# A change to a kernel

A Trainium2 kernel in raw Bass. Each change is traced through the code before it is run; then its result is given, and at the end why.

## The inputs

The reference program's inputs, by name, type and shape:

~~~text
x: float32 [32, 56, 256]
ctx_2048: float32 [32, 1500, 256]
g_xattn: float32 [1]
g_ffn: float32 [1]
L0_xattn_Wq: float32 [256, 256]
L0_xattn_Wk: float32 [256, 256]
L0_xattn_Wv: float32 [256, 256]
L0_ffn_W_gate: float32 [16, 256]
L0_ffn_W_qkv: float32 [768, 256]
~~~

## The kernel

This version passes the check below. Parts that the changes do not touch are left out, as marked.

~~~python
from contextlib import ExitStack
import concourse.bass as bass
from concourse import mybir
F32 = mybir.dt.float32
F32R = mybir.dt.float32r
F16 = mybir.dt.float16
BF16 = mybir.dt.bfloat16
ALU = mybir.AluOpType
ACT = mybir.ActivationFunctionType
AX = mybir.AxisListType
P = 128
B, N, D = 32, 56, 256
M = 1500
H, DH = 32, 8
FH, FD = 16, 16
TILES = 12
MT = M // TILES
PAIRS = B // 2
HALF = 64
IC = D // P
G = 8
HQ = H // 4
SLOTS = ((0, 3), (3, 3), (6, 2))
VW = DH + 1
PAIR_TILES = 2 * TILES
AHEAD_P, AHEAD_T = 3, 5
SEL_W = 4 * VW
SEL_XC = (HQ - 1) * SEL_W
VB = 6
LN_EPS, RMS_EPS = 1e-5, 1e-6
MASKED = -3.0e38
def gated_attention_kernel(nc, x, ctx_in, g_xattn, g_ffn, wq, wk, wv, w_gate, w_qkv, out):
    with ExitStack() as stack:
        def sb(name, shape, dt=F32):
            return stack.enter_context(nc.sbuf_tensor(name, shape, dt))
        def psum(name, shape):
            return stack.enter_context(nc.psum_tensor(name, shape, F32))
        def sem(name):
            return stack.enter_context(nc.semaphore(name))
        S = psum("S", [P, 4, 512])
        PV = psum("PV", [P, 512])
        Y = psum("Y", [P, 512])
        XC = psum("XC", [P, 512])
        XK = psum("XK", [P, 512])
        x_ctx = XC[:, 0:256].rearrange("p (c m) -> p c m", c=IC)
        x_key = XK[:, 0:256].bitcast(F16).rearrange("p (c m) -> p c m", c=4)
        ident = sb("ident", [P, P])
        ident16 = sb("ident16", [P, P], F16)
# ... lines 49 to 53 left out
        gates = sb("gates", [P, 2])
        tg = sb("tg", [P, 2])
        wn_kv = sb("wn_kv", [P, 2, 2, D])
        wn_q = sb("wn_q", [P, 2, D])
        wn_qkv = sb("wn_qkv", [P, 6, D])
        wn_g = sb("wn_g", [FH, D])
        w_hi = sb("w_hi", [P, IC, 2, H, DH], F32R)
        w_lo = sb("w_lo", [P, IC, 2, H, DH], F32R)
        wq_t = sb("wq_t", [P, IC, D])
        wqkv_t = sb("wqkv_t", [P, IC, 3 * D])
        wg_t = sb("wg_t", [P, IC, FH])
        xs = sb("xs", [P, PAIRS + 1, D])
        q_t = sb("q_t", [P, G, PAIRS + 1, P], F16)
        CH = 4
        stats = sb("stats", [P, 2, PAIRS + 1, 6])
        mv = sb("mv", [P, 2, PAIRS, 2])
        ve = sb("ve", [P, 2, PAIRS])
        vln = sb("vln", [P, 2, PAIRS])
        rst = sb("rst", [P, 2, PAIRS])
        nt = sb("nt", [P, CH * H])
        xn = sb("xn", [P, CH, D])
        xn_t = sb("xn_t", [P, CH, IC, P])
        q_sb = sb("q_sb", [P, 2, CH * H, DH])
        q_ms = sb("q_ms", [P, CH * H])
        q_ln = sb("q_ln", [P, CH * H])
        q_r = sb("q_r", [P, CH * H])
        q4 = sb("q4", [P, CH * G, 4, 32], F16)
        cx = sb("cx", [P, 2, TILES, D])
        cth = sb("cth", [P, 2, IC, P], F32R)
        ctl = sb("ctl", [P, 2, IC, P], F32R)
# ... lines 84 to 100 left out
        kt = sb("kt", [P, G, P], F16)
        q_bd = sb("q_bd", [P, 2, G, 4, N], F16)
        prob = sb("prob", [P, 2, H * N])
        q_sq = prob[:, 0, 0:CH * H * DH].rearrange("p (h d) -> p h d", d=DH)
        pvs = sb("pvs", [P, HQ * N])
        got = sb("got", [P, H * VW])
        rden = sb("rden", [P, H])
# ... lines 108 to 130 left out
        pt = sb("pt", [P, 8, P])
        ry = sb("ry", [P, FH])
        yo = sb("yo", [P, FH, FD])
        ld_kv, ld_w, ld_gates, ld_x, ld_pad = map(sem, ("ld_kv", "ld_w", "ld_gates", "ld_x", "ld_pad"))
        s_fill, s_id, s_const, s_wkv, s_wt, s_wc, s_tanh = map(sem, (
            "s_fill", "s_id", "s_const", "s_wkv", "s_wt", "s_wc", "s_tanh"))
        s_dc = sem("s_dc")
        ln_stat, ln_agg, ln_ve, ln_ln, ln_r0, ln_x = map(sem, (
            "ln_stat", "ln_agg", "ln_ve", "ln_ln", "ln_r0", "ln_x"))
        nw = sem("nw")
        q_tr, q_te, q_mm, q_cp, q_sqd, q_msd, q_lnd, q_r0, q_red, q_hat, q_hi, q_lo1, q_lo, q_t4, q_done = map(sem, (
            "q_tr", "q_te", "q_mm", "q_cp", "q_sqd", "q_msd", "q_lnd", "q_r0", "q_red", "q_hat", "q_hi", "q_lo1", "q_lo",
            "q_t4", "q_done"))
# ... lines 144 to 158 left out
            "f_gdif", "f_gexp", "f_kv", "f_rep", "f_t2", "f_kst", "f_ksb", "f_vsb", "f_att", "f_smax", "f_sdif",
            "f_exp"))
        f_t3, f_pt, f_y, f_ry, f_out, f_stored = map(sem, ("f_t3", "f_pt", "f_y", "f_ry", "f_out", "f_stored"))
        def ffn_steps(eng, step):
            for u in range(-4, 2):
                step(u, u)
            with eng.Fori(0, (PAIRS - 6) // 2) as i:
                U = eng.snap(i * 2)
                for u in (2, 3):
                    step(u, U + u)
            for u in range(PAIRS - 4, PAIRS):
                step(u, u)
        def is_tile(t):
            return 0 <= t < PAIRS
        def ffn_store(sp):
            with sp.Fori(0, PAIRS) as t:
                sp.wait_ge(f_out, t + 1)
                for j in range(2):
                    sp.dma_start(out[bass.ds(t * 2 + j, 1)].rearrange("o n d -> (o n) d"),
                                 xs[HALF * j:HALF * j + N, bass.ds(t + 1, 1)].rearrange("p o d -> p (o d)")
                                 ).then_inc(f_stored, 16)
            sp.wait_ge(f_stored, 16 * B)
        def ffn_gpsimd(pool):
            def build_k(T):
                pool.wait_ge(f_kst, T + 1)
# ... lines 184 to 190 left out
        def norm_estimate(act, which):
            act.wait_ge(ln_ve, which + 1)
            nc.scalar.activation(vln[:, which], ve[:, which], ACT.Ln).then_inc(ln_ln, 1)
            act.wait_ge(ln_ln, which + 1)
            nc.scalar.activation(rst[:, which], vln[:, which], ACT.Exp, scale=-0.5).then_inc(ln_r0, 1)
        def newton_step(dve, y, arg, tmp, base):
            nc.vector.tensor_tensor(tmp, y, y, ALU.mult).then_inc(nw, 1)
            dve.wait_ge(nw, base + 1)
            nc.vector.scalar_tensor_tensor(tmp, tmp, -0.5, arg, ALU.mult, ALU.mult).then_inc(nw, 1)
            dve.wait_ge(nw, base + 2)
            nc.vector.scalar_tensor_tensor(y, tmp, 1.5, y, ALU.add, ALU.mult).then_inc(nw, 1)
            dve.wait_ge(nw, base + 3)
        def layer_norm(dve, which, nw_base):
            for t in range(PAIRS):
                dve.wait_ge(ln_stat, which * (PAIRS + 1) + t + 1)
                nc.vector.bn_aggr(mv[:, which, t], stats[:, which, t + 1]).then_inc(ln_agg, 1)
            dve.wait_ge(ln_agg, (which + 1) * PAIRS)
            nc.vector.tensor_scalar(ve[:, which], mv[:, which, :, 1], LN_EPS, None, ALU.add).then_inc(ln_ve, 1)
            dve.wait_ge(ln_r0, which + 1)
            newton_step(dve, rst[:, which], ve[:, which], nt[:, 0:PAIRS], nw_base)
        def normed(dst, which, t):
            tile = bass.ds(t, 1)
            return nc.vector.tensor_scalar(
                dst, xs[:, bass.ds(t + 1, 1)].rearrange("p o d -> p (o d)"), mv[:, which, tile, 0], rst[:, which, tile],
                ALU.subtract, ALU.mult)
        def ffn_scalar(act):
            norm_estimate(act, 1)
            def gate_exp(T):
                act.wait_ge(f_gdif, T + 1)
                nc.scalar.activation(gexp[:], gdif[:], ACT.Exp, accum_out=gsum[:]).then_inc(f_gexp, 1)
# ... lines 221 to 238 left out
            def score_exp(T):
                act.wait_ge(f_sdif, T + 1)
                nc.scalar.activation(pr[:, :, 0:N], sdif[:], ACT.Exp, scale=FD ** -0.5).then_inc(f_exp, 1)
            def q_out(t, T):
                act.wait_ge(f_q, T + 1)
                nc.scalar.copy(qt2[:, t % 2], XK[:, 0:256].rearrange("p (c m) -> p c m", c=2)).then_inc(f_qt, 1)
            def step(u, U):
                if is_tile(u + 3):
                    x_out(U + 3)
                if is_tile(u):
                    probs_out(U)
                if is_tile(u + 2):
                    k_out(u + 2, U + 2)
                if is_tile(u + 1):
                    values(u + 1, U + 1)
                    score_exp(U + 1)
                if is_tile(u + 3):
                    q_out(u + 3, U + 3)
                    gate_exp(U + 3)
            ffn_steps(act, step)
        def ffn_vector(dve):
            layer_norm(dve, 1, 3 + 3 * CH)
            def row(T):
                return xs[:, bass.ds(T + 1, 1)].rearrange("p o d -> p (o d)")
            def gate(t, T):
                logits = XK[:, 256:256 + FH]
                dve.wait_ge(f_q, T + 1)
                dve.wait_ge(f_qt, T + 1)
                nc.vector.tensor_reduce(gmax[:], logits, AX.X, ALU.max).then_inc(f_gate, 1)
                dve.wait_ge(f_gate, T * 6 + 1)
                nc.vector.tensor_scalar(gdif[:], logits, gmax[:], None, ALU.subtract).then_inc(f_gdif, 1)
                nc.vector.scalar_tensor_tensor(gkey[:], logits, gmax[:], first[:], ALU.is_equal, ALU.mult
                                               ).then_inc(f_gate, 1)
                dve.wait_ge(f_gate, T * 6 + 2)
                nc.vector.tensor_reduce(gkmax[:], gkey[:], AX.X, ALU.max).then_inc(f_gate, 1)
                dve.wait_ge(f_gate, T * 6 + 3)
                nc.vector.tensor_scalar(pick[:], gkey[:], gkmax[:], None, ALU.is_equal).then_inc(f_gate, 1)
                dve.wait_ge(f_gate, T * 6 + 4)
                dve.wait_ge(f_proj, T + 1)
                nc.vector.tensor_tensor(kvm[:], Y[:].rearrange("p (e h d) -> p e h d", e=2, h=FH),
                                        pick[:].rearrange("p (e h o) -> p e h o", e=1, o=1)
                                        .broadcast_to((P, 2, FH, FD)), ALU.mult).then_inc(f_gate, 1)
                dve.wait_ge(f_gate, T * 6 + 5)
                nc.vector.tensor_reduce(kvs[:], kvm[:].rearrange("p e h d -> p e d h"), AX.X, ALU.add
# ... lines 283 to 313 left out
            def step(u, U):
                if is_tile(u + 1):
                    centre(u + 1, U + 1)
                if is_tile(u + 4):
                    if u + 4 > 0:
                        dve.wait_ge(f_t1, U + 4)
                    normed(xn2[:], 1, U + 4).then_inc(f_xn, 1)
                if is_tile(u + 3):
                    gate(u + 3, U + 3)
                if is_tile(u):
                    finish(U)
            ffn_steps(dve, step)
        def ffn_tensor(pe):
# ... lines 327 to 377 left out
            def weigh2(t, T):
                pe.wait_ge(f_pt, T + 1)
                pe.wait_ge(f_vsb, T + 1)
                if t > 0:
                    pe.wait_ge(f_out, T)
                for h in range(8):
                    for j in range(2):
                        tail = nc.tensor.matmul(
                            PV[HALF * j:HALF * j + HALF, h * 2 * (FD + 1):(h + 1) * 2 * (FD + 1)],
                            pt[:, h, HALF * j:HALF * j + HALF], vs_bd[:, t % 2, j].rearrange("p h d -> p (h d)"),
                            start=True, stop=True)
                tail.then_inc(f_y, 1)
            def step(u, U):
                if is_tile(u + 1):
                    score2(u + 1, U + 1)
                if is_tile(u + 3):
                    x_transpose(U + 3)
                if is_tile(u):
                    prob_transpose(u, U)
                if is_tile(u + 2):
                    k_transpose(u + 2, U + 2)
                if is_tile(u + 3):
                    project2(u + 3, U + 3)
                if is_tile(u):
                    weigh2(u, U)
            ffn_steps(pe, step)
        def batch_rows(par):
            return slice(HALF * par, HALF * par + N)
        block = stack.enter_context(nc.Block())
        @block.sync
        def _(sp):
            sp.dma_start(wn_kv[:, 0], wk.rearrange("(r p) i -> p r i", p=P)).then_inc(ld_kv, 16)
            sp.dma_start(wn_kv[:, 1], wv.rearrange("(r p) i -> p r i", p=P)).then_inc(ld_kv, 16)
            sp.dma_start(wn_q[:], wq.rearrange("(r p) i -> p r i", p=P)).then_inc(ld_w, 16)
            sp.dma_start(gates[:, 0:1], g_xattn.rearrange("(o a) -> o a", o=1).broadcast_to((P, 1))
                         ).then_inc(ld_gates, 16)
            sp.dma_start(gates[:, 1:2], g_ffn.rearrange("(o a) -> o a", o=1).broadcast_to((P, 1))
                         ).then_inc(ld_gates, 16)
            for j in range(2):
                batch = x.rearrange("(p j) n d -> j n p d", j=2)[j]
                sp.dma_start(xs[HALF * j:HALF * j + N, 1:PAIRS + 1], batch).then_inc(ld_x, 16)
                sp.dma_start(xs[HALF * j + N:HALF * j + HALF, 1:PAIRS + 1], batch[0:HALF - N]).then_inc(ld_x, 16)
            sp.dma_start(wn_qkv[:], w_qkv.rearrange("(r p) i -> p r i", p=P)).then_inc(ld_w, 16)
            sp.dma_start(wn_g[:], w_gate).then_inc(ld_w, 16)
            rows = ctx_in.rearrange("b (p t) d -> b p t d", t=TILES)
            for b in range(2):
                sp.dma_start(cx[MT:P, b], rows[b, 0:P - MT]).then_inc(ld_pad, 16)
                sp.dma_start(cx[0:MT, b], rows[b]).then_inc(ctx_loaded[b], 16)
            with sp.Fori(0, PAIRS - 1) as pair:
                for b in range(2):
                    sp.wait_ge(t1_done, pair * PAIR_TILES + TILES * (b + 1))
                    sp.dma_start(cx[0:MT, b], rows[bass.ds(pair * 2 + (2 + b), 1)].rearrange("o p t d -> (o p) t d")
                                 ).then_inc(ctx_loaded[b], 16)
            sp.wait_ge(t1_done, B * TILES - TILES)
            sp.dma_start(cx[0:MT, 0], rows[0]).then_inc(ctx_loaded[0], 16)
            ffn_store(sp)
        @block.gpsimd
        def _(pool):
            nc.gpsimd.memset(c_eps[:], RMS_EPS)
            nc.gpsimd.memset(c_half[:], -0.5)
            nc.gpsimd.memset(c_three[:], 1.5)
            nc.gpsimd.memset(ident[:], 0.0).then_inc(s_id, 1)
            pool.wait_ge(s_id, 1)
            nc.gpsimd.affine_select(out=ident[:], in_=ident[:], compare_op=ALU.not_equal, fill=1.0, base=0,
                                    pattern=[[-1, P]], channel_multiplier=1).then_inc(s_id, 1)
            nc.gpsimd.memset(causal[:], 0.0).then_inc(s_id, 1)
            pool.wait_ge(s_id, 3)
            nc.gpsimd.affine_select(out=causal[:], in_=causal[:], compare_op=ALU.is_ge, fill=MASKED, base=0,
                                    pattern=[[1, HALF]], channel_multiplier=-1).then_inc(s_id, 1)
            nc.gpsimd.memset(v9[:], 1.0)
            nc.gpsimd.memset(xs[:, 0], 0.0)
            nc.gpsimd.memset(q_t[:, :, PAIRS], 0.0)
            nc.gpsimd.memset(pr[:], 0.0)
            nc.gpsimd.memset(vs_bd[:], 0.0).then_inc(s_fill, 1)
            pool.wait_ge(s_fill, 1)
            for h in range(2):
                tail = nc.gpsimd.memset(vs_bd[HALF * h:HALF * h + HALF, :, :, h, FD], 1.0)
            tail.then_inc(s_fill, 1)
            def build_q(par, pair, g):
                src = q_t[:, g, bass.ds(pair, 1), HALF * par:HALF * par + N]
                nc.gpsimd.tensor_tensor(q_bd[:, par, g], src.broadcast_to((P, 4, N)), mask_q[:], ALU.mult
                                        ).then_inc(qbd_ready, 1)
            def keys_rsqrt(T, k):
                pool.wait_ge(ms_done, T + 1)
                nc.gpsimd.tensor_tensor(kme[:, k % 2], kms[:, k % 2], c_eps[:], ALU.add).then_inc(me_done, 1)
                pool.wait_ge(me_done, T + 1)
                pool.wait_ge(r0_done, T + 1)
                nc.gpsimd.tensor_tensor(kmh[:], kme[:, k % 2], c_half[:], ALU.mult)
                nc.gpsimd.tensor_tensor(kn1[:], kr0[:, k % 2], kr0[:, k % 2], ALU.mult).then_inc(newton, 1)
                pool.wait_ge(newton, T * 4 + 1)
                nc.gpsimd.tensor_tensor(kn2[:], kn1[:], kmh[:], ALU.mult).then_inc(newton, 1)
                pool.wait_ge(newton, T * 4 + 2)
                nc.gpsimd.tensor_tensor(kn3[:], kn2[:], c_three[:], ALU.add).then_inc(newton, 1)
                pool.wait_ge(newton, T * 4 + 3)
                nc.gpsimd.tensor_tensor(kr[:, k % 2], kn3[:], kr0[:, k % 2], ALU.mult).then_inc(newton, 1)
            pool.wait_ge(s_fill, 2)
            pool.wait_ge(s_const, 1)
            pool.wait_ge(q_done, CH)
            for g in range(G):
                build_q(0, 0, g)
            for k in range(AHEAD_P + 1):
                keys_rsqrt(k, k)
            with pool.Fori(0, PAIRS) as pair:
                T0 = pool.snap(pair * PAIR_TILES)
                for k in range(1, PAIR_TILES + 1):
                    keys_rsqrt(T0 + (k + AHEAD_P), k + AHEAD_P)
                    if 2 <= k % TILES < 2 + G:
                        par = k // TILES
                        build_q(1 - par, pair + par, k % TILES - 2)
            ffn_gpsimd(pool)
        @block.scalar
        def _(act):
            act.wait_ge(ld_gates, 32)
            nc.scalar.activation(tg[:], gates[:], ACT.Tanh).then_inc(s_tanh, 1)
            nc.scalar.preload_act_table_set("natural_log_exp_and_others")
            act.wait_ge(s_wt, 1)
            nc.scalar.copy(wq_t[:].rearrange("p c (r o) -> p c r o", r=2),
                           S[:, 2].rearrange("p (c r o) -> p c r o", c=IC, r=2)).then_inc(s_wc, 1)
            for n, bank in enumerate((S[:, 3], Y, XK)):
                nc.scalar.copy(wqkv_t[:, :, n * 256:n * 256 + 256].rearrange("p c (r o) -> p c r o", r=2),
                               bank[:].rearrange("p (c r o) -> p c r o", c=IC, r=2)).then_inc(s_wc, 1)
            nc.scalar.copy(wg_t[:], XC[:, 0:IC * FH].rearrange("p (c o) -> p c o", c=IC)).then_inc(s_wc, 1)
            norm_estimate(act, 0)
            for c in range(CH + 2):
                if 1 <= c <= CH:
                    act.wait_ge(q_msd, c)
                    nc.scalar.activation(q_ln[:], q_ms[:], ACT.Ln).then_inc(q_lnd, 1)
                    act.wait_ge(q_lnd, c)
                    nc.scalar.activation(q_r[:], q_ln[:], ACT.Exp, scale=-0.5).then_inc(q_r0, 1)
                if c < CH:
                    act.wait_ge(q_tr, c + 1)
                    nc.scalar.copy(xn_t[:].rearrange("p (a u) c m -> p a (u c m)", a=2), S[:, 0:2]).then_inc(q_te, 1)
                if c >= 2:
                    act.wait_ge(q_t4, c - 1)
                    for u, bank in enumerate((XC, Y, XK, PV)):
                        tail = nc.scalar.copy(q_t[:, :, (c - 2) * CH + u],
                                              bank[:].bitcast(F16).rearrange("p (g m) -> p g m", g=G))
                    tail.then_inc(q_done, 1)
                if c < CH:
                    act.wait_ge(q_mm, c + 1)
                    if c > 0:
                        act.wait_ge(q_red, c)
                    nc.scalar.activation(q_sq.rearrange("p (a h) d -> p a (h d)", a=2), S[:, 2:4], ACT.Square,
                                         scale=DH ** -0.5).then_inc(q_sqd, 1)
                    nc.scalar.copy(q_sb[:, c % 2].rearrange("p (a h) d -> p a (h d)", a=2), S[:, 2:4]
                                   ).then_inc(q_cp, 1)
            def drain_projection(T, k):
                act.wait_ge(proj_done, T + 1)
                nc.scalar.copy(v9[:, k % VB, 0:H * VW].rearrange("p (h c) -> p h c", c=VW)[:, :, 0:DH],
                               Y[:, 256:512].rearrange("p (h d) -> p h d", d=DH))
                y_keys = Y[:, 0:256].rearrange("p (h d) -> p h d", d=DH)
                nc.scalar.activation(ksq[:, k % 2], y_keys, ACT.Square, scale=DH ** -0.5).then_inc(sq_done, 1)
                if k >= 2:
                    act.wait_ge(khat_done, T - 1)
                nc.scalar.copy(kc[:, k % 2], y_keys).then_inc(y_free, 1)
            def context_hi(T, k):
                act.wait_ge(t1_done, T + 1)
                nc.scalar.copy(cth[:, k % 2], x_ctx).then_inc(cth_ready, 1)
            def keys_estimate(T, k):
                act.wait_ge(me_done, T + 1)
                nc.scalar.activation(kln[:, k % 2], kme[:, k % 2], ACT.Ln).then_inc(kln_done, 1)
                act.wait_ge(kln_done, T + 1)
                nc.scalar.activation(kr0[:, k % 2], kln[:, k % 2], ACT.Exp, scale=-0.5).then_inc(r0_done, 1)
            def exps(T, k, half, scores, done):
                act.wait_ge(scores, T + 1)
# ... lines 543 to 577 left out
        def _(dve):
            for h in range(FH):
                nc.vector.memset(first[:, h:h + 1], float(FH - h))
            dve.wait_ge(s_id, 4)
            nc.vector.tensor_copy(ident16[:], ident[:])
            nc.vector.tensor_reduce(mask4[:], ident[:].rearrange("p (q h d) -> p h q d", q=4, h=4), AX.XY,
                                    ALU.add).then_inc(s_dc, 1)
            nc.vector.tensor_reduce(mask8[:], ident[:].rearrange("p (h d) -> p h d", h=8), AX.X, ALU.add)
            nc.vector.tensor_copy(spread[:], ident[0:HALF, 0:N].rearrange("p (o k) -> p o k", o=1)
                                  .broadcast_to((HALF, 8, N)))
            dve.wait_ge(s_dc, 1)
            nc.vector.tensor_copy(mask_q[:], mask4[:].rearrange("p (h o) -> p h o", o=1).broadcast_to((P, 4, N))
                                  ).then_inc(s_const, 1)
            dve.wait_ge(s_wkv, 1)
            for w in range(2):
                for c in range(IC):
                    for r in range(2):
                        src = S[:, w].rearrange("p (c r h d e) -> p c r e h d", c=IC, r=2, h=8, d=DH)[:, c, r]
                        at = w * 16 + r * 8
                        nc.vector.tensor_copy(w_hi[:, c, :, at:at + 8], src).then_inc(s_dc, 1)
            dve.wait_ge(s_dc, 9)
            for w in range(2):
                for c in range(IC):
                    for r in range(2):
                        src = S[:, w].rearrange("p (c r h d e) -> p c r e h d", c=IC, r=2, h=8, d=DH)[:, c, r]
                        at = w * 16 + r * 8
                        nc.vector.tensor_tensor(w_lo[:, c, :, at:at + 8], src,
                                                w_hi[:, c, :, at:at + 8].bitcast(F32), ALU.subtract
                                                ).then_inc(s_wc, 1)
            dve.wait_ge(ld_x, 64)
            for t in range(PAIRS):
                nc.vector.bn_stats(stats[:, 0, t + 1], xs[:, t + 1]).then_inc(ln_stat, 1)
            layer_norm(dve, 0, 0)
            def rows_normed(c):
                if c > 0:
                    dve.wait_ge(q_tr, c)
                for u in range(CH):
                    tail = normed(xn[:, u], 0, c * CH + u)
                tail.then_inc(ln_x, 1)
            rows_normed(0)
            for c in range(CH + 1):
                if c > 0:
                    dve.wait_ge(q_sqd, c)
                    nc.vector.tensor_reduce(q_ms[:], q_sq, AX.X, ALU.add).then_inc(q_red, 1)
                    dve.wait_ge(q_red, c)
                    nc.vector.tensor_scalar(q_ms[:], q_ms[:], RMS_EPS, None, ALU.add).then_inc(q_msd, 1)
                if c + 1 < CH:
                    rows_normed(c + 1)
                if c > 0:
                    dve.wait_ge(q_r0, c)
                    newton_step(dve, q_r[:], q_ms[:], nt[:], c * 3)
                    dve.wait_ge(q_cp, c)
                    q = q_sb[:, (c - 1) % 2]
                    nc.vector.tensor_tensor(q, q, q_r[:].rearrange("p (h o) -> p h o", o=1)
                                            .broadcast_to((P, CH * H, DH)), ALU.mult).then_inc(q_hat, 1)
                    dve.wait_ge(q_hat, c)
                    if c > 1:
                        dve.wait_ge(q_t4, c - 1)
                    hat = q.rearrange("p (g o h) d -> p g o (h d)", o=1, h=4)
                    nc.vector.tensor_copy(q4[:, :, 0:2], hat.broadcast_to((P, CH * G, 2, 32))).then_inc(q_hi, 1)
                    dve.wait_ge(q_hi, c)
                    nc.vector.tensor_tensor(q4[:, :, 2:3], hat, q4[:, :, 0:1], ALU.subtract).then_inc(q_lo1, 1)
                    dve.wait_ge(q_lo1, c)
                    nc.vector.tensor_copy(q4[:, :, 3], q4[:, :, 2]).then_inc(q_lo, 1)
            def context_lo(T, k):
                dve.wait_ge(cth_ready, T + 1)
                nc.vector.tensor_tensor(ctl[:, k % 2], x_ctx, cth[:, k % 2].bitcast(F32), ALU.subtract
                                        ).then_inc(ctl_ready, 1)
            def keys_ms(T, k):
                dve.wait_ge(sq_done, T + 1)
                nc.vector.tensor_reduce(kms[:, k % 2], ksq[:, k % 2], AX.X, ALU.add).then_inc(ms_done, 1)
            def keys_norm(T, k):
                dve.wait_ge(newton, T * 4 + 4)
                nc.vector.tensor_tensor(khat[:], kc[:, k % 2],
                                        kr[:, k % 2].rearrange("p (h o) -> p h o", o=1).broadcast_to((P, H, DH)),
                                        ALU.mult).then_inc(khat_done, 1)
            hat = khat[:].rearrange("p (g h) d -> p g (h d)", h=4)
            def keys_hi(T, k):
                dve.wait_ge(khat_done, T + 1)
                nc.vector.tensor_copy(kp[:, k % 2, :, 0], hat).then_inc(hi_done, 1)
            def keys_lo(T, k):
                dve.wait_ge(hi_done, T + 1)
# ... lines 660 to 684 left out
            def end_add(par, tile, done):
                rows = batch_rows(par)
                dve.wait_ge(att_done, done)
                row = xs[rows, bass.ds(tile, 1)].rearrange("p o (i l d) -> p (o l) i d", i=4, l=HQ)
                nc.vector.tensor_tensor(row, row, att[rows].rearrange("p (l i) d -> p l i d", i=4), ALU.add
                                        ).then_inc(x1_done, 1)
            def end_stats(tile, done):
                dve.wait_ge(x1_done, done)
                nc.vector.bn_stats(stats[:, 1, bass.ds(tile, 1)].rearrange("p o s -> p (o s)"),
                                   xs[:, bass.ds(tile, 1)].rearrange("p o d -> p (o d)")).then_inc(ln_stat, 1)
# ... lines 695 to 710 left out
                    end_add(par, tile, done)
                if late == 5 and par:
                    end_stats(tile, done)
            dve.wait_ge(q_done, CH)
            nc.vector.memset(PV[:], 1.0).then_inc(pv_done, 1)
            dve.wait_ge(s_tanh, 1)
            context_lo(0, 0)
            context_lo(1, 1)
# ... lines 719 to 739 left out
        @block.tensor
        def _(pe):
            pe.wait_ge(s_id, 4)
            pe.wait_ge(ld_kv, 32)
            for w in range(2):
                for c in range(IC):
                    for r in range(2):
                        tail = nc.tensor.transpose(S[:, w, (c * 2 + r) * P:(c * 2 + r + 1) * P],
                                                   wn_kv[:, w, r, c * P:c * P + P], ident[:])
            tail.then_inc(s_wkv, 1)
            pe.wait_ge(ld_w, 48)
            for c in range(IC):
                for r in range(2):
                    nc.tensor.transpose(S[:, 2, (c * 2 + r) * P:(c * 2 + r + 1) * P], wn_q[:, r, c * P:c * P + P],
                                        ident[:])
            for n, bank in enumerate((S[:, 3], Y, XK)):
                for c in range(IC):
                    for r in range(2):
                        nc.tensor.transpose(bank[:, (c * 2 + r) * P:(c * 2 + r + 1) * P],
                                            wn_qkv[:, 2 * n + r, c * P:c * P + P], ident[:])
            for c in range(IC):
                tail = nc.tensor.transpose(XC[:, c * FH:c * FH + FH], wn_g[:, c * P:c * P + P], ident[0:FH, 0:FH])
            tail.then_inc(s_wt, 1)
            pe.wait_ge(s_wc, 13)
            for c in range(CH + 1):
                if c < CH:
                    pe.wait_ge(ln_x, c + 1)
                    for u in range(CH):
                        for k in range(IC):
                            tail = nc.tensor.transpose(
                                S[:, u // 2, ((u % 2) * IC + k) * P:((u % 2) * IC + k + 1) * P],
                                xn[:, u, k * P:k * P + P], ident[:])
                    tail.then_inc(q_tr, 1)
                    pe.wait_ge(q_te, c + 1)
                    if c > 0:
                        pe.wait_ge(q_cp, c)
                    for u in range(CH):
                        for k in range(IC):
                            tail = nc.tensor.matmul(S[:, 2 + u // 2, (u % 2) * D:(u % 2) * D + D], xn_t[:, u, k],
                                                    wq_t[:, k], start=(k == 0), stop=(k == IC - 1))
                    tail.then_inc(q_mm, 1)
                if c > 0:
                    pe.wait_ge(q_lo, c)
                    if c > 1:
                        pe.wait_ge(q_done, c - 1)
                    for u, bank in enumerate((XC, Y, XK, PV)):
                        for g in range(G):
                            tail = nc.tensor.transpose(bank[:].bitcast(F16)[:, g * P:g * P + P],
                                                       q4[:, u * G + g].rearrange("p a r -> p (a r)"), ident16[:])
                    tail.then_inc(q_t4, 1)
            pe.wait_ge(q_done, CH)
            def context_transpose(T, k):
                tile = k % TILES
                for c in range(IC):
                    tail = nc.tensor.transpose(x_ctx[:, c], cx[:, (k // TILES) % 2, tile, c * P:c * P + P], ident[:])
                tail.then_inc(t1_done, 1)
# ... lines 796 to 880 left out
_INS = ["x", "ctx_2048", "g_xattn", "g_ffn", "L0_xattn_Wq", "L0_xattn_Wk", "L0_xattn_Wv", "L0_ffn_W_gate",
        "L0_ffn_W_qkv"]
def kernel(**inputs):
# ... lines 884 to 889 left out
    for name in _INS:
        a = _np.ascontiguousarray(inputs[name])
        arrays[f"in_{name}_dram"] = a
        args.append(nc.dram_tensor(f"in_{name}_dram", a.shape, _mybir.dt.from_np(a.dtype), kind="ExternalInput").ap())
    args.append(nc.dram_tensor("out_0_dram", (B, N, D), _mybir.dt.float32, kind="ExternalOutput").ap())
# ... lines 895 to 898 left out
~~~

## The check

Each version is built for the chip and then run in the instruction-level simulator with its race detector on. The run must end, and the outputs must be finite and agree with the reference within bounds. A version can fail by a data race, a semaphore race, a deadlock, NaN or inf, wrong values, a read of memory that it has not written, or a refusal by the build. The simulator fills memory that was never written with NaN and refuses most reads of bytes that still belong to an earlier tile.

## Change 1, to the kernel above

~~~diff
--- before.py
+++ after.py
@@ -23,6 +23,8 @@
 SLOTS = ((0, 3), (3, 3), (6, 2))
 VW = DH + 1
 PAIR_TILES = 2 * TILES
+CT = 2
+CHUNKS = PAIRS // CT
 AHEAD_P, AHEAD_T = 3, 5
 SEL_W = 4 * VW
 SEL_XC = (HQ - 1) * SEL_W
@@ -64,20 +66,19 @@
         wg_t = sb("wg_t", [P, IC, FH])
         xs = sb("xs", [P, PAIRS + 1, D])
         q_t = sb("q_t", [P, G, PAIRS + 1, P], F16)
-        CH = 4
         stats = sb("stats", [P, 2, PAIRS + 1, 6])
         mv = sb("mv", [P, 2, PAIRS, 2])
         ve = sb("ve", [P, 2, PAIRS])
         vln = sb("vln", [P, 2, PAIRS])
         rst = sb("rst", [P, 2, PAIRS])
-        nt = sb("nt", [P, CH * H])
-        xn = sb("xn", [P, CH, D])
-        xn_t = sb("xn_t", [P, CH, IC, P])
-        q_sb = sb("q_sb", [P, 2, CH * H, DH])
-        q_ms = sb("q_ms", [P, CH * H])
-        q_ln = sb("q_ln", [P, CH * H])
-        q_r = sb("q_r", [P, CH * H])
-        q4 = sb("q4", [P, CH * G, 4, 32], F16)
+        nt = sb("nt", [P, CT * H])
+        xn = sb("xn", [P, 2, CT, D])
+        xn_t = sb("xn_t", [P, 2, CT, IC, P])
+        q_sb = sb("q_sb", [P, 2, CT * H, DH])
+        q_ms = sb("q_ms", [P, CT * H])
+        q_ln = sb("q_ln", [P, CT * H])
+        q_r = sb("q_r", [P, CT * H])
+        q4 = sb("q4", [P, 2, CT * G, 4, 32], F16)
         cx = sb("cx", [P, 2, TILES, D])
         cth = sb("cth", [P, 2, IC, P], F32R)
         ctl = sb("ctl", [P, 2, IC, P], F32R)
@@ -101,7 +102,7 @@
         kt = sb("kt", [P, G, P], F16)
         q_bd = sb("q_bd", [P, 2, G, 4, N], F16)
         prob = sb("prob", [P, 2, H * N])
-        q_sq = prob[:, 0, 0:CH * H * DH].rearrange("p (h d) -> p h d", d=DH)
+        q_sq = prob[:, 0, 0:2 * CT * H * DH].rearrange("p (b h d) -> p b h d", b=2, d=DH)
         pvs = sb("pvs", [P, HQ * N])
         got = sb("got", [P, H * VW])
         rden = sb("rden", [P, H])
@@ -131,9 +132,10 @@
         pt = sb("pt", [P, 8, P])
         ry = sb("ry", [P, FH])
         yo = sb("yo", [P, FH, FD])
-        ld_kv, ld_w, ld_gates, ld_x, ld_pad = map(sem, ("ld_kv", "ld_w", "ld_gates", "ld_x", "ld_pad"))
-        s_fill, s_id, s_const, s_wkv, s_wt, s_wc, s_tanh = map(sem, (
-            "s_fill", "s_id", "s_const", "s_wkv", "s_wt", "s_wc", "s_tanh"))
+        ld_q, ld_kv, ld_qkv, ld_gates, ld_x, ld_pad = map(sem, (
+            "ld_q", "ld_kv", "ld_qkv", "ld_gates", "ld_x", "ld_pad"))
+        wt_q, wt_kv, wt_qkv, wc_act, wc_kv = map(sem, ("wt_q", "wt_kv", "wt_qkv", "wc_act", "wc_kv"))
+        s_fill, s_id, s_const, s_tanh = map(sem, ("s_fill", "s_id", "s_const", "s_tanh"))
         s_dc = sem("s_dc")
         ln_stat, ln_agg, ln_ve, ln_ln, ln_r0, ln_x = map(sem, (
             "ln_stat", "ln_agg", "ln_ve", "ln_ln", "ln_r0", "ln_x"))
@@ -159,6 +161,17 @@
             "f_gdif", "f_gexp", "f_kv", "f_rep", "f_t2", "f_kst", "f_ksb", "f_vsb", "f_att", "f_smax", "f_sdif",
             "f_exp"))
         f_t3, f_pt, f_y, f_ry, f_out, f_stored = map(sem, ("f_t3", "f_pt", "f_y", "f_ry", "f_out", "f_stored"))
+        def q_steps(eng, step):
+            for c in range(3):
+                step(c, c)
+            with eng.Fori(0, (CHUNKS - 4) // 2) as i:
+                C = eng.snap(i * 2)
+                for c in (3, 4):
+                    step(c, C + c)
+            for c in range(CHUNKS - 1, CHUNKS + 2):
+                step(c, c)
+        def is_chunk(c):
+            return 0 <= c < CHUNKS
         def ffn_steps(eng, step):
             for u in range(-4, 2):
                 step(u, u)
@@ -257,7 +270,7 @@
                     gate_exp(U + 3)
             ffn_steps(act, step)
         def ffn_vector(dve):
-            layer_norm(dve, 1, 3 + 3 * CH)
+            layer_norm(dve, 1, 3 + 3 * CHUNKS)
             def row(T):
                 return xs[:, bass.ds(T + 1, 1)].rearrange("p o d -> p (o d)")
             def gate(t, T):
@@ -401,24 +414,29 @@
                 if is_tile(u):
                     weigh2(u, U)
             ffn_steps(pe, step)
+        def part_banks(c):
+            return (XC, Y) if c % 2 == 0 else (XK, PV)
         def batch_rows(par):
             return slice(HALF * par, HALF * par + N)
         block = stack.enter_context(nc.Block())
         @block.sync
         def _(sp):
+            batches = x.rearrange("(p j) n d -> j n p d", j=2)
+            for part in range(2):
+                at = slice(part * PAIRS // 2, (part + 1) * PAIRS // 2)
+                to = slice(at.start + 1, at.stop + 1)
+                for j in range(2):
+                    sp.dma_start(xs[HALF * j:HALF * j + N, to], batches[j, :, at]).then_inc(ld_x, 16)
+                    sp.dma_start(xs[HALF * j + N:HALF * j + HALF, to], batches[j, 0:HALF - N, at]).then_inc(ld_x, 16)
+                if part == 0:
+                    sp.dma_start(wn_q[:], wq.rearrange("(r p) i -> p r i", p=P)).then_inc(ld_q, 16)
+                    sp.dma_start(wn_g[:], w_gate).then_inc(ld_q, 16)
+                    for n, g in enumerate((g_xattn, g_ffn)):
+                        sp.dma_start(gates[:, n:n + 1], g.rearrange("(o a) -> o a", o=1).broadcast_to((P, 1))
+                                     ).then_inc(ld_gates, 16)
             sp.dma_start(wn_kv[:, 0], wk.rearrange("(r p) i -> p r i", p=P)).then_inc(ld_kv, 16)
             sp.dma_start(wn_kv[:, 1], wv.rearrange("(r p) i -> p r i", p=P)).then_inc(ld_kv, 16)
-            sp.dma_start(wn_q[:], wq.rearrange("(r p) i -> p r i", p=P)).then_inc(ld_w, 16)
-            sp.dma_start(gates[:, 0:1], g_xattn.rearrange("(o a) -> o a", o=1).broadcast_to((P, 1))
-                         ).then_inc(ld_gates, 16)
-            sp.dma_start(gates[:, 1:2], g_ffn.rearrange("(o a) -> o a", o=1).broadcast_to((P, 1))
-                         ).then_inc(ld_gates, 16)
-            for j in range(2):
-                batch = x.rearrange("(p j) n d -> j n p d", j=2)[j]
-                sp.dma_start(xs[HALF * j:HALF * j + N, 1:PAIRS + 1], batch).then_inc(ld_x, 16)
-                sp.dma_start(xs[HALF * j + N:HALF * j + HALF, 1:PAIRS + 1], batch[0:HALF - N]).then_inc(ld_x, 16)
-            sp.dma_start(wn_qkv[:], w_qkv.rearrange("(r p) i -> p r i", p=P)).then_inc(ld_w, 16)
-            sp.dma_start(wn_g[:], w_gate).then_inc(ld_w, 16)
+            sp.dma_start(wn_qkv[:], w_qkv.rearrange("(r p) i -> p r i", p=P)).then_inc(ld_qkv, 16)
             rows = ctx_in.rearrange("b (p t) d -> b p t d", t=TILES)
             for b in range(2):
                 sp.dma_start(cx[MT:P, b], rows[b, 0:P - MT]).then_inc(ld_pad, 16)
@@ -472,7 +490,7 @@
                 nc.gpsimd.tensor_tensor(kr[:, k % 2], kn3[:], kr0[:, k % 2], ALU.mult).then_inc(newton, 1)
             pool.wait_ge(s_fill, 2)
             pool.wait_ge(s_const, 1)
-            pool.wait_ge(q_done, CH)
+            pool.wait_ge(q_done, CHUNKS)
             for g in range(G):
                 build_q(0, 0, g)
             for k in range(AHEAD_P + 1):
@@ -490,37 +508,40 @@
             act.wait_ge(ld_gates, 32)
             nc.scalar.activation(tg[:], gates[:], ACT.Tanh).then_inc(s_tanh, 1)
             nc.scalar.preload_act_table_set("natural_log_exp_and_others")
-            act.wait_ge(s_wt, 1)
-            nc.scalar.copy(wq_t[:].rearrange("p c (r o) -> p c r o", r=2),
-                           S[:, 2].rearrange("p (c r o) -> p c r o", c=IC, r=2)).then_inc(s_wc, 1)
-            for n, bank in enumerate((S[:, 3], Y, XK)):
-                nc.scalar.copy(wqkv_t[:, :, n * 256:n * 256 + 256].rearrange("p c (r o) -> p c r o", r=2),
-                               bank[:].rearrange("p (c r o) -> p c r o", c=IC, r=2)).then_inc(s_wc, 1)
-            nc.scalar.copy(wg_t[:], XC[:, 0:IC * FH].rearrange("p (c o) -> p c o", c=IC)).then_inc(s_wc, 1)
+            def weights_out(dst, bank):
+                nc.scalar.copy(dst.rearrange("p c (r o) -> p c r o", r=2),
+                               bank.rearrange("p (c r o) -> p c r o", c=IC, r=2)).then_inc(wc_act, 1)
+            act.wait_ge(wt_q, 1)
+            weights_out(wq_t[:], S[:, 3])
+            nc.scalar.copy(wg_t[:], S[:, 2, 0:IC * FH].rearrange("p (c o) -> p c o", c=IC)).then_inc(wc_act, 1)
             norm_estimate(act, 0)
-            for c in range(CH + 2):
-                if 1 <= c <= CH:
-                    act.wait_ge(q_msd, c)
+            act.wait_ge(wt_qkv, 1)
+            for n, bank in enumerate((S[:, 1], XC[:], Y[:])):
+                weights_out(wqkv_t[:, :, n * 256:n * 256 + 256], bank)
+            def step(c, C):
+                if is_chunk(c - 1):
+                    act.wait_ge(q_msd, C)
                     nc.scalar.activation(q_ln[:], q_ms[:], ACT.Ln).then_inc(q_lnd, 1)
-                    act.wait_ge(q_lnd, c)
+                    act.wait_ge(q_lnd, C)
                     nc.scalar.activation(q_r[:], q_ln[:], ACT.Exp, scale=-0.5).then_inc(q_r0, 1)
-                if c < CH:
-                    act.wait_ge(q_tr, c + 1)
-                    nc.scalar.copy(xn_t[:].rearrange("p (a u) c m -> p a (u c m)", a=2), S[:, 0:2]).then_inc(q_te, 1)
-                if c >= 2:
-                    act.wait_ge(q_t4, c - 1)
-                    for u, bank in enumerate((XC, Y, XK, PV)):
-                        tail = nc.scalar.copy(q_t[:, :, (c - 2) * CH + u],
-                                              bank[:].bitcast(F16).rearrange("p (g m) -> p g m", g=G))
+                if is_chunk(c):
+                    act.wait_ge(q_tr, C + 1)
+                    nc.scalar.copy(xn_t[:, c % 2].rearrange("p u c m -> p (u c m)"), S[:, c % 2]).then_inc(q_te, 1)
+                if is_chunk(c - 2):
+                    act.wait_ge(q_t4, C - 1)
+                    for u in range(CT):
+                        tail = nc.scalar.copy(
+                            q_t[:, :, bass.ds((C - 2) * CT + u, 1)].rearrange("p g o m -> p g (o m)"),
+                            part_banks(c)[u][:].bitcast(F16).rearrange("p (g m) -> p g m", g=G))
                     tail.then_inc(q_done, 1)
-                if c < CH:
-                    act.wait_ge(q_mm, c + 1)
-                    if c > 0:
-                        act.wait_ge(q_red, c)
-                    nc.scalar.activation(q_sq.rearrange("p (a h) d -> p a (h d)", a=2), S[:, 2:4], ACT.Square,
-                                         scale=DH ** -0.5).then_inc(q_sqd, 1)
-                    nc.scalar.copy(q_sb[:, c % 2].rearrange("p (a h) d -> p a (h d)", a=2), S[:, 2:4]
-                                   ).then_inc(q_cp, 1)
+                if is_chunk(c):
+                    act.wait_ge(q_mm, C + 1)
+                    if c >= 2:
+                        act.wait_ge(q_red, C - 1)
+                    q = S[:, 2 + c % 2].rearrange("p (h d) -> p h d", d=DH)
+                    nc.scalar.activation(q_sq[:, c % 2], q, ACT.Square, scale=DH ** -0.5).then_inc(q_sqd, 1)
+                    nc.scalar.copy(q_sb[:, c % 2], q).then_inc(q_cp, 1)
+            q_steps(act, step)
             def drain_projection(T, k):
                 act.wait_ge(proj_done, T + 1)
                 nc.scalar.copy(v9[:, k % VB, 0:H * VW].rearrange("p (h c) -> p h c", c=VW)[:, :, 0:DH],
@@ -588,57 +609,58 @@
             dve.wait_ge(s_dc, 1)
             nc.vector.tensor_copy(mask_q[:], mask4[:].rearrange("p (h o) -> p h o", o=1).broadcast_to((P, 4, N))
                                   ).then_inc(s_const, 1)
-            dve.wait_ge(s_wkv, 1)
-            for w in range(2):
-                for c in range(IC):
-                    for r in range(2):
-                        src = S[:, w].rearrange("p (c r h d e) -> p c r e h d", c=IC, r=2, h=8, d=DH)[:, c, r]
-                        at = w * 16 + r * 8
-                        nc.vector.tensor_copy(w_hi[:, c, :, at:at + 8], src).then_inc(s_dc, 1)
-            dve.wait_ge(s_dc, 9)
-            for w in range(2):
-                for c in range(IC):
-                    for r in range(2):
-                        src = S[:, w].rearrange("p (c r h d e) -> p c r e h d", c=IC, r=2, h=8, d=DH)[:, c, r]
-                        at = w * 16 + r * 8
-                        nc.vector.tensor_tensor(w_lo[:, c, :, at:at + 8], src,
-                                                w_hi[:, c, :, at:at + 8].bitcast(F32), ALU.subtract
-                                                ).then_inc(s_wc, 1)
-            dve.wait_ge(ld_x, 64)
             for t in range(PAIRS):
+                if t % (PAIRS // 2) == 0:
+                    dve.wait_ge(ld_x, 64 if t == 0 else 128)
                 nc.vector.bn_stats(stats[:, 0, t + 1], xs[:, t + 1]).then_inc(ln_stat, 1)
             layer_norm(dve, 0, 0)
-            def rows_normed(c):
-                if c > 0:
-                    dve.wait_ge(q_tr, c)
-                for u in range(CH):
-                    tail = normed(xn[:, u], 0, c * CH + u)
+            def rows_normed(c, C):
+                if c >= 2:
+                    dve.wait_ge(q_tr, C - 1)
+                for u in range(CT):
+                    tail = normed(xn[:, c % 2, u], 0, C * CT + u)
                 tail.then_inc(ln_x, 1)
-            rows_normed(0)
-            for c in range(CH + 1):
-                if c > 0:
-                    dve.wait_ge(q_sqd, c)
-                    nc.vector.tensor_reduce(q_ms[:], q_sq, AX.X, ALU.add).then_inc(q_red, 1)
-                    dve.wait_ge(q_red, c)
+            rows_normed(0, 0)
+            dve.wait_ge(wt_kv, 1)
+            for part in range(2):
+                if part:
+                    dve.wait_ge(s_dc, 9)
+                for w, bank in enumerate((XK, PV)):
+                    for c in range(IC):
+                        for r in range(2):
+                            src = bank[:].rearrange("p (c r h d e) -> p c r e h d", c=IC, r=2, h=8, d=DH)[:, c, r]
+                            at = w * 16 + r * 8
+                            hi, lo = w_hi[:, c, :, at:at + 8], w_lo[:, c, :, at:at + 8]
+                            if part == 0:
+                                nc.vector.tensor_copy(hi, src).then_inc(s_dc, 1)
+                            else:
+                                nc.vector.tensor_tensor(lo, src, hi.bitcast(F32), ALU.subtract).then_inc(wc_kv, 1)
+            def step(c, C):
+                if is_chunk(c - 1):
+                    dve.wait_ge(q_sqd, C)
+                    nc.vector.tensor_reduce(q_ms[:], q_sq[:, (c - 1) % 2], AX.X, ALU.add).then_inc(q_red, 1)
+                    dve.wait_ge(q_red, C)
                     nc.vector.tensor_scalar(q_ms[:], q_ms[:], RMS_EPS, None, ALU.add).then_inc(q_msd, 1)
-                if c + 1 < CH:
-                    rows_normed(c + 1)
-                if c > 0:
-                    dve.wait_ge(q_r0, c)
-                    newton_step(dve, q_r[:], q_ms[:], nt[:], c * 3)
-                    dve.wait_ge(q_cp, c)
+                if is_chunk(c + 1):
+                    rows_normed(c + 1, C + 1)
+                if is_chunk(c - 1):
+                    dve.wait_ge(q_r0, C)
+                    newton_step(dve, q_r[:], q_ms[:], nt[:], C * 3)
+                    dve.wait_ge(q_cp, C)
                     q = q_sb[:, (c - 1) % 2]
                     nc.vector.tensor_tensor(q, q, q_r[:].rearrange("p (h o) -> p h o", o=1)
-                                            .broadcast_to((P, CH * H, DH)), ALU.mult).then_inc(q_hat, 1)
-                    dve.wait_ge(q_hat, c)
-                    if c > 1:
-                        dve.wait_ge(q_t4, c - 1)
+                                            .broadcast_to((P, CT * H, DH)), ALU.mult).then_inc(q_hat, 1)
+                    dve.wait_ge(q_hat, C)
+                    if c >= 3:
+                        dve.wait_ge(q_t4, C - 2)
                     hat = q.rearrange("p (g o h) d -> p g o (h d)", o=1, h=4)
-                    nc.vector.tensor_copy(q4[:, :, 0:2], hat.broadcast_to((P, CH * G, 2, 32))).then_inc(q_hi, 1)
-                    dve.wait_ge(q_hi, c)
-                    nc.vector.tensor_tensor(q4[:, :, 2:3], hat, q4[:, :, 0:1], ALU.subtract).then_inc(q_lo1, 1)
-                    dve.wait_ge(q_lo1, c)
-                    nc.vector.tensor_copy(q4[:, :, 3], q4[:, :, 2]).then_inc(q_lo, 1)
+                    parts = q4[:, (c - 1) % 2]
+                    nc.vector.tensor_copy(parts[:, :, 0:2], hat.broadcast_to((P, CT * G, 2, 32))).then_inc(q_hi, 1)
+                    dve.wait_ge(q_hi, C)
+                    nc.vector.tensor_tensor(parts[:, :, 2:3], hat, parts[:, :, 0:1], ALU.subtract).then_inc(q_lo1, 1)
+                    dve.wait_ge(q_lo1, C)
+                    nc.vector.tensor_copy(parts[:, :, 3], parts[:, :, 2]).then_inc(q_lo, 1)
+            q_steps(dve, step)
             def context_lo(T, k):
                 dve.wait_ge(cth_ready, T + 1)
                 nc.vector.tensor_tensor(ctl[:, k % 2], x_ctx, cth[:, k % 2].bitcast(F32), ALU.subtract
@@ -711,7 +733,7 @@
                     end_add(par, tile, done)
                 if late == 5 and par:
                     end_stats(tile, done)
-            dve.wait_ge(q_done, CH)
+            dve.wait_ge(q_done, CHUNKS)
             nc.vector.memset(PV[:], 1.0).then_inc(pv_done, 1)
             dve.wait_ge(s_tanh, 1)
             context_lo(0, 0)
@@ -740,54 +762,56 @@
         @block.tensor
         def _(pe):
             pe.wait_ge(s_id, 4)
+            def transpose_weights(banks, natural):
+                for n, bank in enumerate(banks):
+                    for c in range(IC):
+                        for r in range(2):
+                            tail = nc.tensor.transpose(bank[:, (c * 2 + r) * P:(c * 2 + r + 1) * P],
+                                                       natural[:, 2 * n + r, c * P:c * P + P], ident[:])
+                return tail
+            pe.wait_ge(ld_q, 32)
+            transpose_weights((S[:, 3],), wn_q)
+            for c in range(IC):
+                tail = nc.tensor.transpose(S[:, 2, c * FH:c * FH + FH], wn_g[:, c * P:c * P + P], ident[0:FH, 0:FH])
+            tail.then_inc(wt_q, 1)
             pe.wait_ge(ld_kv, 32)
-            for w in range(2):
-                for c in range(IC):
-                    for r in range(2):
-                        tail = nc.tensor.transpose(S[:, w, (c * 2 + r) * P:(c * 2 + r + 1) * P],
-                                                   wn_kv[:, w, r, c * P:c * P + P], ident[:])
-            tail.then_inc(s_wkv, 1)
-            pe.wait_ge(ld_w, 48)
-            for c in range(IC):
-                for r in range(2):
-                    nc.tensor.transpose(S[:, 2, (c * 2 + r) * P:(c * 2 + r + 1) * P], wn_q[:, r, c * P:c * P + P],
-                                        ident[:])
-            for n, bank in enumerate((S[:, 3], Y, XK)):
-                for c in range(IC):
-                    for r in range(2):
-                        nc.tensor.transpose(bank[:, (c * 2 + r) * P:(c * 2 + r + 1) * P],
-                                            wn_qkv[:, 2 * n + r, c * P:c * P + P], ident[:])
-            for c in range(IC):
-                tail = nc.tensor.transpose(XC[:, c * FH:c * FH + FH], wn_g[:, c * P:c * P + P], ident[0:FH, 0:FH])
-            tail.then_inc(s_wt, 1)
-            pe.wait_ge(s_wc, 13)
-            for c in range(CH + 1):
-                if c < CH:
-                    pe.wait_ge(ln_x, c + 1)
-                    for u in range(CH):
+            transpose_weights((XK, PV), wn_kv[:].rearrange("p w r i -> p (w r) i")).then_inc(wt_kv, 1)
+            pe.wait_ge(ld_qkv, 16)
+            transpose_weights((S[:, 1], XC, Y), wn_qkv).then_inc(wt_qkv, 1)
+            def step(c, C):
+                if is_chunk(c):
+                    pe.wait_ge(ln_x, C + 1)
+                    if c == 1:
+                        pe.wait_ge(wc_act, 5)
+                    for u in range(CT):
                         for k in range(IC):
-                            tail = nc.tensor.transpose(
-                                S[:, u // 2, ((u % 2) * IC + k) * P:((u % 2) * IC + k + 1) * P],
-                                xn[:, u, k * P:k * P + P], ident[:])
+                            tail = nc.tensor.transpose(S[:, c % 2, (u * IC + k) * P:(u * IC + k + 1) * P],
+                                                       xn[:, c % 2, u, k * P:k * P + P], ident[:])
                     tail.then_inc(q_tr, 1)
-                    pe.wait_ge(q_te, c + 1)
-                    if c > 0:
-                        pe.wait_ge(q_cp, c)
-                    for u in range(CH):
+                    pe.wait_ge(q_te, C + 1)
+                    if c == 0:
+                        pe.wait_ge(wc_act, 2)
+                    if c >= 2:
+                        pe.wait_ge(q_cp, C - 1)
+                    for u in range(CT):
                         for k in range(IC):
-                            tail = nc.tensor.matmul(S[:, 2 + u // 2, (u % 2) * D:(u % 2) * D + D], xn_t[:, u, k],
+                            tail = nc.tensor.matmul(S[:, 2 + c % 2, u * D:u * D + D], xn_t[:, c % 2, u, k],
                                                     wq_t[:, k], start=(k == 0), stop=(k == IC - 1))
                     tail.then_inc(q_mm, 1)
-                if c > 0:
-                    pe.wait_ge(q_lo, c)
-                    if c > 1:
-                        pe.wait_ge(q_done, c - 1)
-                    for u, bank in enumerate((XC, Y, XK, PV)):
+                if is_chunk(c - 1):
+                    pe.wait_ge(q_lo, C)
+                    if c == 2:
+                        pe.wait_ge(wc_kv, 8)
+                    if c >= 3:
+                        pe.wait_ge(q_done, C - 2)
+                    for u in range(CT):
                         for g in range(G):
-                            tail = nc.tensor.transpose(bank[:].bitcast(F16)[:, g * P:g * P + P],
-                                                       q4[:, u * G + g].rearrange("p a r -> p (a r)"), ident16[:])
+                            tail = nc.tensor.transpose(part_banks(c - 1)[u][:].bitcast(F16)[:, g * P:g * P + P],
+                                                       q4[:, (c - 1) % 2, u * G + g].rearrange("p a r -> p (a r)"),
+                                                       ident16[:])
                     tail.then_inc(q_t4, 1)
-            pe.wait_ge(q_done, CH)
+            q_steps(pe, step)
+            pe.wait_ge(q_done, CHUNKS)
             def context_transpose(T, k):
                 tile = k % TILES
                 for c in range(IC):
~~~

### Trace

1. The diff, hunk by hunk.
   - Constants: `CT = 2`, `CHUNKS = PAIRS // CT` = 8; `CH` goes.
   - Buffers: `xn`, `xn_t`, `q4` become two slots of two tiles; `q_sb`, `q_ms`, `q_ln`, `q_r`, `nt` halve to 64 heads; `q_sq` becomes [P,2,64,8] inside `prob`.
   - Semaphores: `ld_w`, `s_wkv`, `s_wt`, `s_wc` go; `ld_q`, `ld_qkv`, `wt_q`, `wt_kv`, `wt_qkv`, `wc_act`, `wc_kv` come.
   - `q_steps`, `is_chunk`, `part_banks` added; the `nw` base for the second norm changes.
   - Sync: x loaded in two parts on `ld_x`, between them wq, w_gate and the gates; then kv, then qkv.
   - Pool and vector `q_done` waits become `CHUNKS`.
   - Scalar: weight copies from S3, S2, then S1, XC, Y; the chunk loop becomes `step`.
   - Vector: bn_stats with two `ld_x` waits; w_hi/w_lo from XK and PV; `step`.
   - Tensor: weight transposes moved among banks; `step`.

2. Loop coverage. `q_steps` runs 0, 1, 2; then `Fori(0, 2)` with C offsets 0 and 2 gives 3, 4, 5, 6; then 7, 8, 9. Static c and dynamic C share parity because the offset is even. `is_chunk(c + 1)` at static 4 is true, and its largest real value is 7. Chunks 0 to 7 are each visited once for c, c-1 and c-2. Counts of `q_done`, `q_t4` and `q_lo` end at 8, matching `wait_ge(q_done, CHUNKS)`.

3. Newton counts. Norm 0 uses `nw` 1 to 3. Chunk step C has base 3C: C=1 uses 4 to 6, C=8 uses 25 to 27. The second norm starts at `3 + 3 * CHUNKS` = 27. The counts agree.

4. Shapes. `q_sq` takes 2·2·32·8 = 1024 of 1792 columns. `nt[:, 0:PAIRS]` needs 16 of 64. The `q_t` destination with `ds((C - 2) * CT + u, 1)` becomes [P,8,128], as does the f16 bank view (1024 halves / 8). The last index is (9-2)·2+1 = 15, within 17. Buffer totals do not grow.

5. Weight banks. Does PE overwrite a weight bank before its reader? Chunk 0 transposes go to S0, unused before. Its matmul into S2 follows `wait_ge(wc_act, 2)`, after wq (S3) and wg (S2) were copied. Chunk 1 transposes to S1 follow `wait_ge(wc_act, 5)`, which also frees XC and Y for chunk 0's q4 transposes later in that step. XK and PV are taken at c=2 after `wait_ge(wc_kv, 8)`. The increments are 2+3=5 on scalar and 8 on vector; `s_dc` reaches 1+8=9. Since PE passes both waits, `w_hi`, `w_lo`, `wqkv_t` and `wg_t` are ready for later use.

6. Slot reuse, middle trip C=5.
   - `xn` slot 1: vector waits `q_tr` >= 4, so chunk 3 was transposed.
   - S1: PE waited `q_te` >= 4 after chunk 3.
   - `xn_t` slot 1: scalar waited `q_mm` >= 5 in step 4.
   - S3 matmul: `q_cp` >= 4 covers chunk 3; the square precedes the copy in scalar's strict FIFO.
   - `q_sq` slot 1: `q_red` >= 4.
   - `q_sb` slot 1: is chunk 3's reader finished? `q_red` alone does not say, but scalar has just waited `q_t4` >= 4, which implies `q_lo` >= 4 and every read of that slot.
   - `q4` for chunk 4 in step 5: `q_t4` >= 3 covers chunk 2.
   - Banks for chunk 4: `q_done` >= 3 covers chunk 2. Parities match between `part_banks(c - 1)` on PE and `part_banks(c)` for c-2 on scalar.
   - `q_r`, `q_ms`: the chain `q_hat`, then `q_msd`, then `q_r0` orders them.

7. Deadlock walk. PE needs only loads up to `wt_qkv`. Scalar passes `ld_gates`, `wt_q`, then `ln_ve` from vector. Vector passes `ld_x`, `ln_r0`, `wt_kv` and reaches step 0. In step 1 scalar's `q_msd` >= 1 comes from vector after `q_sqd` >= 1, issued in scalar step 0; PE's `q_te` >= 2 follows. In step 2 `q_t4` >= 1 was issued in PE step 1. In step 3 `q_done` >= 1 was issued in scalar step 2. At c=8 and 9 only drains remain. No cycle appears in the printed lines.

8. Loads. Slices: `at` = 0:8 then 8:16, `to` = 1:9 then 9:17; each part issues four DMAs with `.then_inc(ld_x, 16)`, so 64 per part. `ld_q` gets 32, `ld_gates` 32, `ld_kv` 32, `ld_qkv` 16; each of those is waited for at its full total.

9. The new wait is `dve.wait_ge(ld_x, 64 if t == 0 else 128)`. Can 64 be reached without all of part 0? The sync queue issues part 1 with no wait between it and part 0, so eight DMAs share `ld_x`. The Trainium skill's DMA page states that completion is not FIFO per issuing engine, and that two in-flight DMAs sharing one semaphore let the later one's early completions fill the count. Part 1's increments can therefore stand in for one of part 0's, for example the 8-row pad load or the 56-row load. `bn_stats` at t=0..7 would then read `xs` rows still being written. The old code waited for 64 as the total of all four loads, where no other increment could help.

10. Does another line close it? The four DMAs between the parts use other semaphores and sync waits on none. Vector has no other wait on part 0 before its first `bn_stats`. Nothing closes it. The wait at t=8 for 128 is a full total and is sound.

11. Other places. The omitted lines of `project`, `score` and `exps` cannot be checked for their waits. `prob` reuse after the q phase is ordered by scalar's `q_t4` >= 8, which follows vector's last `q_sq` read.

12. Weighing. Chunk rotation, banks and counts hold. The one fault is the partial wait on `ld_x` at 64, which increments of part-1 loads can meet. It lies at vector's first read of `xs`, ahead of everything else examined. The expected report is a semaphore race; the unordered read of `xs` is its consequence. A pass remains possible if the checker treats one queue's completions as ordered.

Verdict before the run: it fails with a semaphore race (chance of passing: 30 in 100).

### Result

The version failed with a semaphore race.

~~~text
SemaphoreRace: DVE (I-1720) waits for semaphore $104 ld_x >= 64, which can be met by SP (I-52) (incremented it to 16), SP (I-53) (incremented it to 32), SP (I-54) (incremented it to 48), SP (I-55) (incremented it to 64) and also by SP (I-60) (incremented it to 80), SP (I-61) (incremented it to 96), SP (I-62) (incremented it to 112), SP (I-63) (incremented it to 128): on hardware the wait may pass after either.
~~~

## Trying a fix

Steps 9 and 10 found it. In the message, SP I-52 to I-55 are part 0's four loads, which bring `ld_x` to 64; I-60 to I-63 are part 1's, which take it to 128 and may fill the vector wait I-1720. Each part needs its own semaphore.

~~~diff
--- before.py
+++ after.py
@@ -133,6 +133,6 @@
         ry = sb("ry", [P, FH])
         yo = sb("yo", [P, FH, FD])
-        ld_q, ld_kv, ld_qkv, ld_gates, ld_x, ld_pad = map(sem, (
-            "ld_q", "ld_kv", "ld_qkv", "ld_gates", "ld_x", "ld_pad"))
+        ld_q, ld_kv, ld_qkv, ld_gates, ld_x, ld_x2, ld_pad = map(sem, (
+            "ld_q", "ld_kv", "ld_qkv", "ld_gates", "ld_x", "ld_x2", "ld_pad"))
         wt_q, wt_kv, wt_qkv, wc_act, wc_kv = map(sem, ("wt_q", "wt_kv", "wt_qkv", "wc_act", "wc_kv"))
         s_fill, s_id, s_const, s_tanh = map(sem, ("s_fill", "s_id", "s_const", "s_tanh"))
@@ -426,7 +426,8 @@
                 at = slice(part * PAIRS // 2, (part + 1) * PAIRS // 2)
                 to = slice(at.start + 1, at.stop + 1)
+                loaded = (ld_x, ld_x2)[part]
                 for j in range(2):
-                    sp.dma_start(xs[HALF * j:HALF * j + N, to], batches[j, :, at]).then_inc(ld_x, 16)
-                    sp.dma_start(xs[HALF * j + N:HALF * j + HALF, to], batches[j, 0:HALF - N, at]).then_inc(ld_x, 16)
+                    sp.dma_start(xs[HALF * j:HALF * j + N, to], batches[j, :, at]).then_inc(loaded, 16)
+                    sp.dma_start(xs[HALF * j + N:HALF * j + HALF, to], batches[j, 0:HALF - N, at]).then_inc(loaded, 16)
                 if part == 0:
                     sp.dma_start(wn_q[:], wq.rearrange("(r p) i -> p r i", p=P)).then_inc(ld_q, 16)
@@ -612,5 +613,5 @@
             for t in range(PAIRS):
                 if t % (PAIRS // 2) == 0:
-                    dve.wait_ge(ld_x, 64 if t == 0 else 128)
+                    dve.wait_ge(ld_x if t == 0 else ld_x2, 64)
                 nc.vector.bn_stats(stats[:, 0, t + 1], xs[:, t + 1]).then_inc(ln_stat, 1)
             layer_norm(dve, 0, 0)
~~~

Each part now posts 4 × 16 = 64 on its own semaphore, so both vector waits ask for a full total that no other load can supply, and the split loading stays. One semaphore is added and no SBUF or PSUM. The remaining risks are a left-out wait on `ld_x` above 64, the semaphore total, and a second fault in the chunk loop that this early one hid. The printed slot, bank and count chains hold, so a pass is likely. Chance of passing: 87 in 100.

The patched version passed the check.

The pass confirms that two separate full totals remove the race and that no second fault which this check can see lay behind it; the patched version was not run on a chip. It cures the fault and adds no order beyond each part's own loads. The split loading and the early start of `bn_stats` stay, at the price of one semaphore.

## Why change 1 failed

The rule comes from the Trainium skill's DMA page: completion is not FIFO per issuing engine, so a wait for less than the total of what can be in flight on a shared semaphore does not say which of the loads have landed. Before the change `ld_x` had only four loads, each over all 16 pairs, and 64 was that total.

The fault could show on a chip too: `bn_stats` could read rows of `xs` still in flight, and the DMA page reports stale data from such sharing on trn2. Whether this kernel reads stale rows on a chip was not tried.

The trace in hindsight. The forecast before the first run was right. Steps 9 and 10 decided it.

Step 7 is wrong where it says "At c=8 and 9 only drains remain". At c=8 `is_chunk(c - 1)` holds for chunk 7, so vector still normalises it and writes `q4`, scalar runs Ln and Exp, and PE transposes it. Only c=9 is a drain alone. The same step's "PE needs only loads up to `wt_qkv`" is also too narrow: PE first waits for `s_id` >= 4, which pool raises without waiting on any other engine. The absence of a cycle in the printed lines stands.

The result settles step 12's doubt for this wait: the checker does not treat the two parts' increments of `ld_x`, all from one queue, as ordered. Step 11 leans on left-out lines for who writes `prob` next. The patched version keeps the chunk rotation, banks and counts of steps 2 to 6 and passed with them.

To carry over. When a load is split into parts on one semaphore so that a reader can start early, check whether the wait for the first part counts everything that can be in flight on that semaphore. A smaller value can be met by the later part's increments, even from the same queue, unless those increments are ordered after the wait or after the increments that it counts.
